# A change to a kernel

A Trainium2 kernel in raw Bass. Each change is traced through the code before it is run; then its result is given, and at the end why.

## The inputs

From the reference program:

~~~python
kernel_name = 'mk_lm_tower_d1_tok_ids1024_r4_519e41'
~~~

The reference program's inputs, by name, type and shape:

~~~text
x: int32 [8, 1024]
L0_tok_emb_table: float32 [64, 179]
L0_tok_proj_w: float32 [77, 2112]
L0_tok_proj_b: float32 [77]
L0_tok_window: float32 [64]
L0_attn_Wq: float32 [256, 256]
L0_attn_bq: float32 [256]
L0_attn_Wk: float32 [256, 256]
L0_attn_bk: float32 [256]
L0_attn_Wv: float32 [256, 256]
L0_attn_bv: float32 [256]
L0_attn_Wo: float32 [256, 256]
L0_attn_bo: float32 [256]
L0_ffn_w_router: float32 [8, 256]
L0_ffn_w_gate: float32 [512, 256]
L0_ffn_w_down: float32 [8, 256, 512]
~~~

## The kernel

This version passes the check below. Parts that the changes do not touch are left out, as marked.

~~~python
import concourse.bass as bass
from concourse import mybir
from contextlib import ExitStack
F32 = mybir.dt.float32
BF16 = mybir.dt.bfloat16
I32 = mybir.dt.int32
U32 = mybir.dt.uint32
ALU = mybir.AluOpType
ACT = mybir.ActivationFunctionType
AX = mybir.AxisListType
B, T, V, D = 8, 1024, 64, 256
P = 128
# ... lines 13 to 17 left out
NH, HD, HALF = 16, 16, 8
GH, NG = 4, 4
NE, HID, CAP = 8, 512, 1280
NTOK = B * T
NTILE = NTOK // P
# ... lines 23 to 30 left out
HEAD_TILES = [
# ... lines 32 to 44 left out
NSTEP = len(HEAD_TILES)
STEPS = NG * NSTEP
TILES_OF_STEP = [4, 4, 4, 4, 2]
TILES_OF_GROUP = sum(TILES_OF_STEP)
def max_banks():
# ... lines 50 to 55 left out
    for i in range(4, NT):
        w = P * (i + 1) - 512
        per = min(GH, 512 // w)
        for h in range(0, GH, per):
# ... lines 60 to 78 stand in the diff
    g, t = divmod(s, NSTEP)
    if g + 1 == NG and not pre:
        return 0, range(0)
    n = sum(TILES_OF_STEP[:t]) + k
# ... lines 83 to 89 stand in the diff
    if t == 3 and s < STEPS:
        out.append((g, 0))
    if t == 1 and (g >= 1 or post):
        out.append((g - 1, 1))
    return out
def copied_in(s, post):
    return turns_of(s + 1, post)
def body_uses(pre, post):
    r = []
# ... lines 99 to 107 stand in the diff
    "pro": [("emb", k) for k in range(4)] + [("xT", k) for k in range(4)] + [("qk", k) for k in QK_ORDER]
    + [("v", k) for k in range(4)] + [("max", NG, m) for m in range(len(MAXB))] + [("mT", NG)],
    "first": body_uses(True, False),
    "mid": body_uses(True, True),
# ... lines 112 to 140 left out
def build(nc, ins, out):
# ... lines 142 to 144 left out
    with top:
        def dram(name, shape, dt):
            return nc.dram_tensor(name, shape, dt, kind="Internal").ap()
        scratch = {
# ... lines 149 to 162 left out
def wait_for(eng, sem, value):
    if not isinstance(value, int) or value > 0:
        eng.wait_ge(sem, value)
def features(nc, scratch, keep, x_frames, pw, window, c_dft, c_ident, c_mask, c_iota):
    ctx = ExitStack()
    with ctx:
        def sb(name, shape, dt=F32):
            return ctx.enter_context(nc.sbuf_tensor(name, shape, dt))
        def sem(name):
            return ctx.enter_context(nc.semaphore(name))
# ... lines 173 to 192 left out
        loaded, consts_in, masks_kept = sem("loaded"), sem("consts_in"), sem("masks_kept")
        zero_set, zero_out = sem("zero_set"), sem("zero_out")
        ids_float, window_on = sem("ids_float"), sem("window_on")
        onehot_made, spectrum_done = sem("onehot_made"), sem("spectrum_done")
        squared, powered, mag_done = sem("squared"), sem("powered"), sem("mag_done")
        z_done, z_copied, z_turned, z_kept = sem("z_done"), sem("z_copied"), sem("z_turned"), sem("z_kept")
        with nc.Block() as block:
            @block.sync
            def _(sp):
                for dst, src in ((xf_i[:], x_frames), (keep["iota"][:], c_iota), (win[:], window),
                                 (dft[:], c_dft), (keep["ident"][:], c_ident)):
                    sp.dma_start(dst, src).then_inc(loaded, 16)
# ... lines 205 to 207 left out
                sp.dma_start(scratch["yslot"][NSLOT:NSLOT + P, :], zero[:]).then_inc(zero_out, 16)
# ... lines 209 to 211 left out
            def _(dve):
# ... lines 213 to 215 left out
                nc.vector.tensor_scalar(dftw[:], dft[:], win[:, 0:1], None, ALU.mult).then_inc(window_on, 1)
                dve.wait_ge(ids_float, 1)
                for n in range(len(groups) + 1):
# ... lines 219 to 227 left out
                    if n >= 1:
                        a, k = groups[n - 1]
                        dve.wait_ge(squared, n)
                        nc.vector.tensor_tensor(power[:, a:a + k, :], square[:, (n - 1) % 2, 0:k, 0:NFREQ],
                                                square[:, (n - 1) % 2, 0:k, NFREQ:W], ALU.add).then_inc(powered, 1)
# ... lines 233 to 274 left out
def attention(nc, scratch, keep, x_tok, emb, pb, wq, bq, wk, bk, wv, bv, wo, bo, wr, c_interp, c_rope):
    ctx = ExitStack()
    with ctx:
        def sb(name, shape, dt=F32):
            return ctx.enter_context(nc.sbuf_tensor(name, shape, dt))
        def sem(name):
            return ctx.enter_context(nc.semaphore(name))
# ... lines 282 to 308 left out
        parts = sb("parts_sb", [P, 2, 3, 2, T // 2], BF16)
# ... lines 310 to 325 left out
        weights_in, ids_in, set_once, e_ready = sem("weights_in"), sem("ids_in"), sem("set_once"), sem("e_ready")
        ring_filled, ring_freed_act, ring_freed_dve = sem("ring_filled"), sem("ring_freed_act"), sem("ring_freed_dve")
        stats_done, aggr_done, rstd_done, normed = ([sem(f"{n}{i}") for i in range(2)] for n in
                                                    ("stats_done", "aggr_done", "rstd_done", "normed"))
        h_out, hp_in, hp_biased, h2_out, xn2_out = sem("h_out"), sem("hp_in"), sem("hp_biased"), sem("h2_out"), sem("xn2_out")
        rot_dve, rot_pool = sem("rot_dve"), sem("rot_pool")
        parts_out = [sem("q_parts_out"), sem("k_parts_out")]
        stack_in = sem("stack_in")
        st_done, exp_done, pv_done, pv_half, pv_freed = (sem("st_done"), sem("exp_done"), sem("pv_done"),
                                                         sem("pv_half"), sem("pv_freed"))
        max_joined, m_hi, m_diff, m_parts, m_rows = (
            sem("max_joined"), sem("m_hi"), sem("m_diff"), sem("m_parts"), sem("m_rows"))
        rec_done, vals_in = sem("rec_done"), sem("vals_in")
        ROT = 10
# ... lines 340 to 343 left out
        def wait_freed(eng, rg, use):
            act_reads, n = rg.freed(use)
            wait_for(eng, ring_freed_act if act_reads else ring_freed_dve, n)
# ... lines 347 to 354 left out
        def filled(eng, rg, use):
            eng.wait_ge(ring_filled, rg.filled(use))
            return ring[rg.at[use] % NB]
        def rotary(eng, ops, rg, b, i, c, buf, rot_sem, start, n):
# ... lines 359 to 362 left out
            if n == 0:
                wait_freed(eng, rg, ("qk", 4 * i + 2 * c + 1))
            if n not in (1, 4):
                wait_for(eng, rot_sem, start + n)
            if n == 6:
                wait_for(eng, parts_out[i], 16 * (2 * b + c))
            eng.nop(nofuse=True)
            if n == 0:
                ins = ops.tensor_tensor(t1, x1, cos, ALU.mult)
            elif n == 1:
                ins = ops.tensor_tensor(t2, x2, sin, ALU.mult)
            elif n == 2:
                ins = ops.tensor_tensor(turned[:, buf, 0, :], t1, t2, ALU.subtract)
            elif n == 3:
                ins = ops.tensor_tensor(t1, x1, sin, ALU.mult)
            elif n == 4:
                ins = ops.tensor_tensor(t2, x2, cos, ALU.mult)
            elif n == 5:
                ins = ops.tensor_tensor(turned[:, buf, 1, :], t1, t2, ALU.add)
            elif n == 6:
                ins = ops.tensor_copy(parts[:, i, 0], turned[:, buf])
            elif n == 7:
                ins = ops.tensor_tensor(both, turned[:, buf], parts[:, i, 0], ALU.subtract)
            elif n == 8:
                ins = ops.tensor_copy(parts[:, i, 1], both)
# ... lines 388 to 397 stand in the diff
            w_rows += [(qk_bias[:, 0, :], bq), (qk_bias[:, 1, :], bk), (rope[:], c_rope),
                       (bv_sb[:], bv.to_broadcast([P, D])), (bo_sb[:], bo.to_broadcast([P, D])),
                       (e_lhs[V:KE, :], c_interp), (e_rhs[0:V, 0:DEMB], emb),
                       (e_rhs[KE - 1:KE, DEMB:D], pb)]
            sp.wait_ge(set_once, 1)
            for dst, src in w_rows:
                sp.dma_start(dst, src).then_inc(weights_in, 16)
            def rows_of(name, b):
                return scratch[name][bass.ds(b * T, T), :].rearrange("(t p) d -> p t d", p=P)
            def load_ids(rg, b):
                wait_for(sp, ring_filled, rg.start[0])
                sp.nop(nofuse=True)
                sp.dma_start(ids, x_tok[bass.ds(b, 1), :].to_broadcast([V, T])).then_inc(ids_in, 16)
            def store_h(rg, b):
# ... lines 412 to 426 stand in the diff
                        sp.wait_ge(parts_out[i], 16 * 2 * (b + 1))
                        sp.nop(nofuse=True)
                wait_for(sp, st_done, b * NTILES + (g - 1) * TILES_OF_GROUP)
                sp.nop(nofuse=True)
                for row, term, n in ((0, 0, 3), (3, 1, 2), (5, 2, 1)):
                    for i, buf in enumerate((qs, ks)):
                        terms = (slice(0, n), slice(term, term + 1))[i]
                        src = scratch["parts"][bass.ds(b, 1), i, terms, :, g * GH:(g + 1) * GH, :]
# ... lines 435 to 441 left out
            def load_hp(b):
                wait_for(sp, h2_out, 16 * b)
                sp.nop(nofuse=True)
                sp.wait_ge(h_out, 16 * (b + 1))
                sp.nop(nofuse=True)
                sp.dma_start(hp[:], rows_of("h", b)).then_inc(hp_in, 16)
            def store_h2(rg, b):
                wait_freed(sp, rg, ("wo", 3))
                sp.nop(nofuse=True)
                sp.dma_start(rows_of("h2", b), hp[:]).then_inc(h2_out, 16)
            def store_xn2(b):
                sp.wait_ge(normed[1], NT * (b + 1))
                sp.nop(nofuse=True)
                sp.dma_start(rows_of("xn2", b), xn[:]).then_inc(xn2_out, 16)
            def body(b, rg, pre, post):
                stacks(b, 1)
                if pre:
                    load_ids(rg, b + 1)
                if post:
                    load_hp(b - 1)
                if pre:
                    store_h(rg, b + 1)
                shift_rows(rg, 1)
# ... lines 465 to 480 stand in the diff
                    shift_rows(rg, NG)
# ... lines 482 to 489 stand in the diff
            with sp.Fori(1, B - 1) as b:
                body(b, Ring("mid", b), True, True)
            body(B - 1, Ring("last", B - 1), False, True)
# ... lines 493 to 498 left out
            sp.wait_ge(m_rows, 16 * NG * B)
            sp.wait_ge(stack_in, 16 * LOADS * NG * B)
        @block.gpsimd
        def _(pool):
            pool.wait_ge(weights_in, 16 * N_W)
            def copy_values(rg, b, g):
                if rg:
                    wait_freed(pool, rg, ("v", 3))
                wait_for(pool, pv_done, (b - 1) * STEPS + (g + 1) * NSTEP)
                pool.nop(nofuse=True)
                nc.gpsimd.tensor_copy(vals[:, :, g * GH:(g + 1) * GH, 0:HD],
                                      vnext[:, :, g * GH:(g + 1) * GH, :]).then_inc(vals_in, 1)
            def turn_k(rg, b):
                for n in range(ROT):
                    rotary(pool, nc.gpsimd, rg, b, 1, 0, 1, rot_pool, ROT * b, n)
            def add_bias(b):
                pool.wait_ge(hp_in, 16 * (b + 1))
                nc.gpsimd.tensor_tensor(hp[:], hp[:], bo_sb[:].unsqueeze(1).to_broadcast([P, NT, D]),
                                        ALU.add).then_inc(hp_biased, 1)
# ... lines 518 to 535 left out
        def _(act):
            def evac(rg, use, b):
                name, k = use
                src = filled(act, rg, use)[:]
                if name == "emb":
# ... lines 541 to 544 left out
                    nc.scalar.activation(h[:, 2 * k:2 * k + 2, :].rearrange("p t d -> p (t d)"), src,
                                         ACT.Copy).then_inc(ring_freed_act, 1)
# ... lines 547 to 550 left out
                else:
                    nc.scalar.activation(xnT[:, :, 256 * k:256 * (k + 1)], src.rearrange("p (c t) -> p c t", c=2),
                                         ACT.Copy).then_inc(ring_freed_act, 1)
            def exps(b, s, k, done):
                t = s % NSTEP
# ... lines 556 to 558 left out
                dst = probs[:, s % 2, k, :] if t < NSTEP - 1 else probs[:, s % 2, 2 * k:2 * k + 2, 0:512]
                src = st[done % 2][:] if t < NSTEP - 1 else st[done % 2][:].rearrange("p (h q) -> p h q", h=2)
                nc.scalar.activation(dst, src, ACT.Exp, scale=SCALE).then_inc(exp_done, 1)
            def copy_sums(b, g, half):
                if g < 0:
                    b, g = b - 1, NG - 1
                if half == 0:
                    act.wait_ge(pv_half, b * NG + g + 1)
                else:
                    act.wait_ge(pv_done, b * STEPS + (g + 1) * NSTEP)
                wait_for(act, rec_done, 2 * NG * b + 2 * g + half - 1)
                nc.scalar.activation(sums[:, half, :], pv[:], ACT.Copy).then_inc(pv_freed, 1)
            def body(b, rg, pre, post):
                done = 0
                for s in range(STEPS):
                    for k in range(TILES_OF_STEP[s % NSTEP]):
                        exps(b, s, k, done)
                        done += 1
# ... lines 577 to 582 stand in the diff
            act.wait_ge(weights_in, 16 * N_W)
            rg = Ring("pro")
            for name in ("emb", "xT"):
                for k in range(4):
                    evac(rg, (name, k), 0)
            for k in QK_ORDER:
                evac(rg, ("qk", k), 0)
            body(0, Ring("first"), True, False)
            with act.Fori(1, B - 1) as b:
# ... lines 592 to 599 left out
        def _(dve):
# ... lines 601 to 636 left out
            def normalise(rg, b, f, tiles):
                if tiles[0] == 0:
                    wait_for(dve, xn2_out, 16 * (b - 2 if f == 0 else b))
                    wait_for(dve, ring_filled, rg.filled(("xT", 3)) if f and ("xT", 3) in rg.at else rg.start[0])
                    dve.nop(nofuse=True)
                for t in tiles:
                    nc.vector.tensor_scalar(xn[:, t, :], (h, hp)[f][:, t, :], mv[:, f, t, 0:1], rstd[:, f, 0, t:t + 1],
                                            ALU.subtract, ALU.mult).then_inc(normed[f], 1)
# ... lines 645 to 650 left out
            def maxima(rg, g, m):
                i, k0, w, heads, part = MAXB[m]
                src = filled(dve, rg, ("max", g, m))[:, 0:w * len(heads)].rearrange("p (h k) -> p h k", k=w)
                dst = mx[:, i, heads[0]:heads[-1] + 1] if part == 0 else mx2[:, i - 4, heads[0]:heads[-1] + 1]
                nc.vector.tensor_reduce(dst, src, AX.X, ALU.max).then_inc(ring_freed_dve, 1)
            def shift(rg, b, g):
                at = NG * b + g + 1
                wait_freed(dve, rg, ("max", g, len(MAXB) - 1))
                nc.vector.tensor_tensor(mx[:, 4:8, :], mx[:, 4:8, :], mx2[:], ALU.max).then_inc(max_joined, 1)
                dve.wait_ge(max_joined, at)
                nc.vector.tensor_copy(mparts[:, 0].rearrange("p h i -> p i h"), mx[:]).then_inc(m_hi, 1)
                dve.wait_ge(m_hi, at)
                nc.vector.tensor_tensor(mrest[:], mx[:], mparts[:, 0].rearrange("p h i -> p i h"),
                                        ALU.subtract).then_inc(m_diff, 1)
                dve.wait_ge(m_diff, at)
                nc.vector.tensor_copy(mparts[:, 1].rearrange("p h i -> p i h"), mrest[:]).then_inc(m_parts, 1)
                bank = filled(dve, rg, ("mT", g))
                wait_for(dve, m_rows, 16 * (NG * b + g))
                nc.vector.tensor_copy(mT[:], bank[0:64, 0:64].bitcast(BF16)).then_inc(ring_freed_dve, 1)
            def scale_half(rg, b, g, half):
# ... lines 671 to 675 left out
                nc.vector.reciprocal(rec[:], src[:, :, :, HD:HD + 1]).then_inc(rec_done, 1)
                dve.wait_ge(rec_done, 2 * NG * b + 2 * g + half + 1)
                dst = attn[:, 4 * half:4 * half + 4, g * GH * HD:(g + 1) * GH * HD]
                nc.vector.tensor_tensor(dst.rearrange("p t (h v) -> p t h v", h=GH), src[:, :, :, 0:HD],
                                        rec[:].to_broadcast([P, 4, GH, HD]), ALU.mult).then_inc(ring_freed_dve, 1)
            def read(rg, use, b):
                name, k = use
                bank = filled(dve, rg, use)
                if name == "v":
                    if k == 0:
                        wait_for(dve, vals_in, NG * b)
                    nc.vector.tensor_tensor(vnext[:, 2 * k:2 * k + 2], bank[:].rearrange("p (t h v) -> p t h v", t=2, h=NH),
                                            bv_sb[:].rearrange("p (h v) -> p h v", h=NH).unsqueeze(1)
                                            .to_broadcast([P, 2, NH, HD]), ALU.add).then_inc(ring_freed_dve, 1)
                elif name == "wo":
                    if k == 0:
                        dve.wait_ge(hp_biased, b + 1)
                    nc.vector.tensor_tensor(hp[:, 2 * k:2 * k + 2, :], bank[:].rearrange("p (t d) -> p t d", t=2),
                                            hp[:, 2 * k:2 * k + 2, :], ALU.add).then_inc(ring_freed_dve, 1)
                else:
                    nc.vector.tensor_copy(keep["logits"][:, bass.ds(b * NT, NT), :].rearrange("p t e -> p (t e)"),
                                          bank[:, 0:NT * NE]).then_inc(ring_freed_dve, 1)
            def between(rg, b, s, k, pre, post):
                if pre:
                    if (s, k) == (0, 3):
                        embedding_operands(b + 1)
                    if s == 2:
# ... lines 703 to 710 stand in the diff
                if post:
                    if s == 7:
# ... lines 713 to 731 stand in the diff
            rg = Ring("pro")
            embedding_operands(0)
            norm_stats(rg, 0, 0, range(NT))
            deviation(0, 0)
            normalise(rg, 0, 0, range(NT))
            for n in range(2 * ROT):
                dve_rotary(dve, rg, 0, n // ROT, n % ROT)
            for k in range(4):
                read(rg, ("v", k), 0)
            for n in range(2 * ROT, 3 * ROT):
                dve_rotary(dve, rg, 0, n // ROT, n % ROT)
            for m in range(len(MAXB)):
                maxima(rg, NG, m)
            shift(rg, -1, NG)
            body(0, Ring("first"), True, False)
            with dve.Fori(1, B - 1) as b:
# ... lines 748 to 758 left out
        def _(pe):
# ... lines 760 to 810 left out
            def max_bank(rg, b, g, m):
                i, k0, w, heads, part = MAXB[m]
                bank = take(pe, rg, ("max", g, m))
                if m == 0:
                    pe.wait_ge(stack_in, 16 * LOADS * (NG * b + g + 1))
# ... lines 816 to 823 left out
            def max_turn(rg, b, g):
                bank = take(pe, rg, ("mT", g))
                pe.wait_ge(m_parts, NG * b + g + 1)
                pe.nop(nofuse=True)
                nc.tensor.transpose(bank[0:64, 0:64].bitcast(BF16), mparts[:].rearrange("p s h i -> p (s h i)"),
                                    identb).then_inc(ring_filled, 1)
            def score_tile(b, s, k, done):
                g, t = divmod(s, NSTEP)
                if t == 0 and k == 0:
                    pe.wait_ge(m_rows, 16 * (NG * b + g + 1))
# ... lines 834 to 856 left out
            def sum_step(b, s, part):
                g, t = divmod(s, NSTEP)
                if part == 0:
                    pe.wait_ge(exp_done, b * NTILES + TILES_OF_GROUP * g + sum(TILES_OF_STEP[:t + 1]))
                    if t == 0:
                        pe.wait_ge(vals_in, NG * b + g + 1)
                        wait_for(pe, pv_freed, 2 * NG * b + 2 * g)
                    if PV_ORDER[t][0]:
                        sum_pieces(s, 0).then_inc(pv_half if t == 1 else pv_done, 1)
                elif PV_ORDER[t][1]:
                    if t == 1:
                        pe.wait_ge(pv_freed, 2 * NG * b + 2 * g + 1)
                    sum_pieces(s, 1).then_inc(pv_done, 1)
            def turn_half(rg, b, g, half):
                bank = take(pe, rg, ("turn", g, half))
                if g < 0:
                    b, g = b - 1, NG - 1
                pe.wait_ge(pv_freed, 2 * NG * b + 2 * g + half + 1)
# ... lines 875 to 877 left out
            def body(b, rg, pre, post):
                done = 0
                for s in range(STEPS):
                    tiles = TILES_OF_STEP[s % NSTEP]
                    for k in range(tiles):
                        score_tile(b, s, k, done)
                        done += 1
# ... lines 885 to 890 stand in the diff
                                sum_step(*at, 0)
                            if k == (2 if tiles > 2 else 1):
                                sum_step(*at, 1)
                        for m in ms[2:]:
# ... lines 895 to 902 stand in the diff
            for name in ("emb", "xT"):
                for k in range(4):
                    extra(rg, (name, k), 0)
            for k in QK_ORDER:
# ... lines 907 to 909 left out
            for m in range(len(MAXB)):
                max_bank(rg, -1, NG, m)
            max_turn(rg, -1, NG)
            body(0, Ring("first"), True, False)
            with pe.Fori(1, B - 1) as b:
# ... lines 915 to 923 left out
def experts(nc, scratch, keep, wg, wd, out):
    ctx = ExitStack()
    with ctx:
        def sb(name, shape, dt=F32):
            return ctx.enter_context(nc.sbuf_tensor(name, shape, dt))
        def sem(name):
            return ctx.enter_context(nc.semaphore(name))
        def psum(name):
            return ctx.enter_context(nc.psum_tensor(name, [P, 512], F32))
        N = NTILE
        logits = keep["logits"]
        route = {n: sb("r_" + n, [P, N, NE]) for n in
                 ("l", "g", "t", "eq", "sel", "pre", "pos", "ex", "ex2", "first", "second", "e")}
        one = {n: sb("o_" + n, [P, N]) for n in ("mx", "sum", "rs", "n0", "v2", "need", "va", "vb", "wden")}
        slot_f = sb("slot_f", [P, N, 2])
        slot = sb("slot", [P, N, 2], I32)
        weight = sb("weight", [P, N, 2])
        selb = sb("selb", [P, N, NE], BF16)
# ... lines 942 to 945 left out
        slot_hl = sb("slot_hl", [P, 2, N, 2], I32)
        slot_hlf = sb("slot_hlf", [P, 2, N, 2])
        place_hot = sb("place_hot", [P, 2, TG, 2, P], BF16)
        tile_hot = sb("tile_hot", [P, 2, TG, 2, 3, NC], BF16)
        token_f = sb("token_f", [P, 2, NC])
        token = sb("token", [P, NC], I32)
        c_rows = keep["iota"][:, V + 2 + NE:V + 2 + NE + P]
        NX = 4
        idx = sb("idx", [P, NX, 2], I32)
        NXS = 5
        xidx = sb("xidx", [P, NXS, 2], I32)
        wg_sb = sb("wg_sb", [P, 2, HID])
        wd_sb = sb("wd_sb", [P, 2, 4, D])
        UN = 2
        NU = CAP // (UN * P)
        xs = sb("xs", [P, NXS, UN, D])
        xT = sb("xT", [P, 2, 2, UN * P])
        eneg = sb("eneg", [P, 2, 2, 512])
        hT = sb("hT", [P, 2, 4, UN * P])
        ys = sb("ys", [P, 2, UN * D])
        ya = sb("ya", [P, NX, D])
        yb = sb("yb", [P, NX, D])
        hh = sb("hh", [P, NX, D])
        oo = sb("oo", [P, NX, D])
        wcol = sb("wcol", [P, NX, 2])
        tb = [psum(f"tb{i}") for i in range(2)]
        hbk = [psum(f"hbk{i}") for i in range(4)]
        yb_ = [psum(f"ybk{i}") for i in range(2)]
        w_in, tri_done, route_step = sem("w_in"), sem("tri_done"), sem("route_step")
        exp_out = sem("exp_out")
        hot_made, hot_used = sem("hot_made"), sem("hot_used")
        idx_set = sem("idx_set")
        wd_in = [sem(f"wd_in{i}") for i in range(2)]
        xs_in = [sem(f"xs_in{i}") for i in range(NXS)]
        x_turned, xT_made, hid_done, e_done, r_done, h_made = (sem("x_turned"), sem("xT_made"), sem("hid_done"),
                                                              sem("e_done"), sem("r_done"), sem("h_made"))
        d_done = sem("d_done")
        y_done, y_copied = sem("y_done"), sem("y_copied")
        y_out = [sem(f"y_out{i}") for i in range(2)]
        gidx_set = sem("gidx_set")
        ya_in = [sem(f"ya_in{i}") for i in range(NX)]
        hh_in = [sem(f"hh_in{i}") for i in range(NX)]
        mixed, half_mixed, wcol_set = sem("mixed"), sem("half_mixed"), sem("wcol_set")
        o_out = [sem(f"o_out{i}") for i in range(NX)]
        count = [0]
        marks = {}
        block = ctx.enter_context(nc.Block())
        n_units = NE * NU
        def copy_out(act, pair, m):
            n = pair * (2 * NU) + m
            act.wait_ge(y_done, n + 1)
            wait_for(act, y_out[m % 2], 16 * (pair * NU + m // 2))
            nc.scalar.activation(ys[:, m % 2, :], yb_[m % 2][:], ACT.Copy).then_inc(y_copied, 1)
        def store_y(sp, pair, m):
            n = pair * (2 * NU) + m
            wait_for(sp, y_copied, n + 1)
            sp.dma_start(scratch["yslot"][bass.ds(n * UN * P, UN * P), :].rearrange("(t p) d -> p t d", p=P),
                         ys[:, m % 2, :].rearrange("p (t d) -> p t d", t=UN)).then_inc(y_out[m % 2], 16)
        @block.vector
        def _(dve):
# ... lines 1006 to 1009 left out
            def wide(a):
                return a[:].unsqueeze(2).to_broadcast([P, N, NE])
# ... lines 1012 to 1019 left out
            step(v.tensor_reduce(o["n0"][:], r["eq"][:], AX.X, ALU.add))
            step(v.scalar_tensor_tensor(r["t"][:], r["eq"][:], -1e4, r["l"][:], ALU.mult, ALU.add))
            step(v.tensor_reduce(o["v2"][:], r["t"][:], AX.X, ALU.max))
            step(v.tensor_scalar(o["n0"][:], o["n0"][:], 1.5, None, ALU.is_lt))
            step(v.tensor_tensor(o["v2"][:], o["v2"][:], o["n0"][:], ALU.mult))
# ... lines 1025 to 1033 left out
            step(v.tensor_tensor(r["pre"][:], r["pre"][:], wide(o["need"]), ALU.is_lt))
# ... lines 1035 to 1080 left out
            for gr in range(N // TG):
# ... lines 1082 to 1091 left out
                v.tensor_scalar(hot[:, :, :, 1, :], hot[:, :, :, 0, :], keep["iota"][:, V:V + 1], None,
                                ALU.mult).then_inc(hot_made, 1)
                v.tensor_tensor(hot[:, :, :, 2, :], hot[:, :, :, 0, :],
                                c_rows[:, ts].unsqueeze(2).unsqueeze(3).to_broadcast([P, TG, 2, NC]),
                                ALU.mult).then_inc(hot_made, 1)
            dve.wait_ge(hot_used, N // TG)
            sums = hbk[0][:, 0:2 * NC].rearrange("p (k c) -> p k c", k=2)
            step(v.tensor_scalar(token_f[:, 1, :], sums[:, 1, :], float(P), None, ALU.mult))
            step(v.tensor_tensor(token_f[:, 0, :], sums[:, 0, :], token_f[:, 1, :], ALU.add))
            step(v.tensor_copy(token[:], token_f[:, 0, :]))
            marks["tokens"] = count[0]
            def expert_pair(pair):
                for m in range(2 * NU):
                    n = pair * (2 * NU) + m
                    wait_for(dve, x_turned, n + 1)
                    if m >= 2:
                        wait_for(dve, hid_done, 2 * n - 2)
                    v.tensor_copy(xT[:, m % 2].rearrange("p c t -> p (c t)"), tb[m % 2][:]).then_inc(xT_made, 1)
                    for f in range(2):
                        e_, d_ = eneg[:, f, 0, :], eneg[:, f, 1, :]
                        dve.wait_ge(e_done, 2 * n + f + 1)
                        wait_for(dve, h_made, 2 * n + f - 1) if m else wait_for(dve, h_made, 2 * n)
                        v.tensor_scalar(d_, e_, 1.0, None, ALU.add).then_inc(d_done, 1)
                        dve.wait_ge(d_done, 2 * n + f + 1)
                        v.reciprocal(d_, d_).then_inc(r_done, 1)
                        wait_for(dve, r_done, 2 * n + f + 1)
                        if m >= 2:
                            wait_for(dve, y_done, n - 1)
                        v.tensor_tensor(hT[:, m % 2, 2 * f:2 * f + 2, :].rearrange("p f t -> p (f t)"),
                                        hbk[2 * (m % 2) + f][:], d_, ALU.mult).then_inc(h_made, 1)
            expert_pair(0)
            with dve.Fori(1, NE // 2) as pair:
                expert_pair(pair)
            def tile_group(q):
                for i in range(NX):
                    n = q * NX + i
                    dve.wait_ge(ya_in[i], 32 * (q + 1))
                    dve.wait_ge(hh_in[i], 16 * (q + 1))
                    wait_for(dve, o_out[i], 16 * q)
                    v.tensor_copy(wcol[:, i, :], weight[:, bass.ds(n, 1), :].rearrange("p t k -> p (t k)")
                                  ).then_inc(wcol_set, 1)
                    dve.wait_ge(wcol_set, n + 1)
                    v.scalar_tensor_tensor(hh[:, i, :], ya[:, i, :], wcol[:, i, 0:1], hh[:, i, :],
                                           ALU.mult, ALU.add).then_inc(half_mixed, 1)
                    dve.wait_ge(half_mixed, n + 1)
                    v.scalar_tensor_tensor(oo[:, i, :], yb[:, i, :], wcol[:, i, 1:2], hh[:, i, :],
                                           ALU.mult, ALU.add).then_inc(mixed, 1)
            tile_group(0)
            with dve.Fori(1, N // NX) as q:
                tile_group(q)
        @block.scalar
        def _(act):
            act.wait_ge(route_step, marks["logits"])
            nc.scalar.activation(route["e"][:], route["l"][:], ACT.Exp).then_inc(exp_out, 1)
            def expert_pair(pair):
                for m in range(2 * NU):
                    n = pair * (2 * NU) + m
                    for f in range(2):
                        act.wait_ge(hid_done, 2 * n + f + 1)
                        wait_for(act, r_done, 2 * n + f - 1) if m else wait_for(act, r_done, 2 * n)
                        nc.scalar.activation(eneg[:, f, 0, :], hbk[2 * (m % 2) + f][:], ACT.Exp,
                                             scale=-1.0).then_inc(e_done, 1)
                    if m >= 1:
                        copy_out(act, pair, m - 1)
                copy_out(act, pair, 2 * NU - 1)
            expert_pair(0)
            with act.Fori(1, NE // 2) as pair:
                expert_pair(pair)
        @block.tensor
        def _(pe):
            pe.wait_ge(route_step, marks["chosen"])
            for k in range(2):
                nc.tensor.matmul(tb[k][:], keep["b16"][:, 3 + k, :], selb[:].rearrange("p t e -> p (t e)"),
                                 start=True, stop=True).then_inc(tri_done, 1)
            pe.wait_ge(w_in, 16)
            for gr in range(N // TG):
                pe.wait_ge(hot_made, 3 * (gr + 1))
                for t in range(TG):
                    for k in range(2):
                        mm = nc.tensor.matmul(hbk[0][:, 0:2 * NC], place_hot[:, gr % 2, t, k, :],
                                              tile_hot[:, gr % 2, t, k, 1:3, :].rearrange("p a c -> p (a c)"),
                                              start=(gr == 0 and t == 0 and k == 0),
                                              stop=(gr == N // TG - 1 and t == TG - 1 and k == 1))
                mm.then_inc(hot_used, 1)
            pe.wait_ge(route_step, marks["tokens"])
            def out_rows(pair, m):
                n = pair * (2 * NU) + m
                wait_for(pe, h_made, 2 * n + 2)
                if m % NU == 0:
                    pe.wait_ge(wd_in[m // NU], 16 * (pair + 1))
                wait_for(pe, y_copied, n - 1) if m >= 2 else wait_for(pe, y_copied, pair * (2 * NU))
# ... lines 1183 to 1186 left out
                mm.then_inc(y_done, 1)
            def expert_pair(pair):
                for m in range(2 * NU):
                    n = pair * (2 * NU) + m
                    pe.wait_ge(xs_in[m % NXS], 32 * (pair * 2 + m // NXS + 1))
                    wait_for(pe, xT_made, n - 1) if m >= 2 else wait_for(pe, xT_made, pair * (2 * NU))
# ... lines 1193 to 1196 left out
                    mm.then_inc(x_turned, 1)
                    pe.wait_ge(xT_made, n + 1)
                    wait_for(pe, h_made, 2 * n - 2) if m >= 2 else wait_for(pe, h_made, pair * (4 * NU))
                    for f in range(4):
# ... lines 1201 to 1204 left out
                        if f % 2:
                            mm.then_inc(hid_done, 1)
# ... lines 1207 to 1210 left out
            with pe.Fori(1, NE // 2) as pair:
                expert_pair(pair)
        @block.sync
        def _(sp):
            sp.dma_start(wg_sb[:], wg).then_inc(w_in, 16)
            def expert_pair(pair):
                for m in range(2 * NU):
                    n = pair * (2 * NU) + m
                    if m % NU == 0:
                        e = m // NU
                        wait_for(sp, y_done, pair * (2 * NU))
                        sp.dma_start(wd_sb[:, e], wd[bass.ds(pair * 2 + e, 1)].rearrange("o p f d -> (o p) f d")
# ... lines 1223 to 1225 left out
                for m in range(2 * NU - 3, 2 * NU):
                    store_y(sp, pair, m)
            expert_pair(0)
            with sp.Fori(1, NE // 2) as pair:
                expert_pair(pair)
            for i in range(2):
                sp.wait_ge(y_out[i], 16 * (n_units // 2))
            def tile_group(q):
                for i in range(NX):
                    n = q * NX + i
                    wait_for(sp, mixed, q * NX)
                    sp.dma_start(hh[:, i, :], scratch["h2"][bass.ds(n * P, P), :]).then_inc(hh_in[i], 16)
                for i in range(NX):
                    n = q * NX + i
                    sp.wait_ge(mixed, n + 1)
                    sp.dma_start(out[bass.ds(n * P, P), :], oo[:, i, :]).then_inc(o_out[i], 16)
            tile_group(0)
            with sp.Fori(1, N // NX) as q:
                tile_group(q)
            for i in range(NX):
                sp.wait_ge(o_out[i], 16 * (N // NX))
        @block.gpsimd
        def _(pool):
            pool.wait_ge(route_step, marks["tokens"])
            def expert_pair(pair):
                for m in range(2 * NU):
                    n = pair * (2 * NU) + m
                    wait_for(pool, x_turned, n - NXS + 1) if m >= NXS else wait_for(pool, x_turned, pair * (2 * NU))
                    pool.nop(nofuse=True)
                    nc.gpsimd.tensor_copy(xidx[:, m % NXS, :], token[:, bass.ds(n * UN, UN)]).then_inc(idx_set, 1)
                    pool.wait_ge(idx_set, n + 1)
                    pool.nop(nofuse=True)
                    for t in range(UN):
                        nc.gpsimd.indirect_dma_start(
                            xs[:, m % NXS, t, :], None, scratch["xn2"],
                            bass.IndirectOffsetOnAxis(xidx[:, m % NXS, t:t + 1].bitcast(U32), 0)
                            ).then_inc(xs_in[m % NXS], 16)
            expert_pair(0)
            with pool.Fori(1, NE // 2) as pair:
                expert_pair(pair)
            for i in range(2):
                pool.wait_ge(y_out[i], 16 * (n_units // 2))
            def tile_group(q):
                for i in range(NX):
                    n = q * NX + i
                    wait_for(pool, ya_in[i], 32 * q)
                    pool.nop(nofuse=True)
                    nc.gpsimd.tensor_copy(idx[:, i, :], slot[:, bass.ds(n, 1), :].rearrange("p t k -> p (t k)")
                                          ).then_inc(gidx_set, 1)
                for i in range(NX):
                    n = q * NX + i
                    pool.wait_ge(gidx_set, n + 1)
                    wait_for(pool, mixed, q * NX)
                    pool.nop(nofuse=True)
                    for k, dst in enumerate((ya, yb)):
                        nc.gpsimd.indirect_dma_start(
                            dst[:, i, :], None, scratch["yslot"],
                            bass.IndirectOffsetOnAxis(idx[:, i, k:k + 1].bitcast(U32), 0)).then_inc(ya_in[i], 16)
            tile_group(0)
            with pool.Fori(1, N // NX) as q:
                tile_group(q)
# ... lines 1287 to 1342 left out
~~~

## The check

Each version is built for the chip and then run in the instruction-level simulator with its race detector on. The run must end, and the outputs must be finite and agree with the reference within bounds. A version can fail by a data race, a semaphore race, a deadlock, NaN or inf, wrong values, a read of memory that it has not written, or a refusal by the build. The simulator fills memory that was never written with NaN and refuses most reads of bytes that still belong to an earlier tile.

## Change 1, to the kernel above

~~~diff
--- before.py
+++ after.py
@@ -60,19 +60,20 @@
             out.append((i, 512, w, list(range(h, h + per)), 1))
     return out
 MAXB = max_banks()
-MAX_FROM, MAX_TILES = 2, 13
+MAX_FROM, MAX_TILES = 3, 12
 def max_quota(tile_no):
     if tile_no < MAX_FROM:
         return 0
     return min(len(MAXB), -(-(tile_no + 1 - MAX_FROM) * len(MAXB) // MAX_TILES))
 POST_USES = {(2, k): [("aT", k)] for k in range(4)} | {(3, k): [("wo", k)] for k in range(4)} \
     | {(11, k): [("x2T", k)] for k in range(4)} | {(12, 0): [("logit", 0)]}
-QK_ORDER = (4, 5, 0, 1, 2, 3, 6, 7)
+QK_ORDER = (4, 5, 0, 1, 6, 7, 2, 3)
 PRE_USES = {(1, k): [("emb", k)] for k in range(4)} | {(6, k): [("xT", k)] for k in range(4)} \
     | {(7 + k // 4, k % 4): [("qk", QK_ORDER[k])] for k in range(8)} \
     | {(9, k): [("v", 2 * k), ("v", 2 * k + 1)] for k in range(2)}
 ROTARY = dict(zip([(s, k) for s in range(8, 14) for k in range(TILES_OF_STEP[s % NSTEP])],
-                  [2, 2, 1, 1, 2, 2, 2, 2, 2, 1, 1, 1, 1, 1, 1, 1, 1, 1, 2, 1, 1, 1]))
+                  [2, 2, 1, 1, 3, 2, 2, 2, 2, 1, 1, 1, 1, 1, 1, 1, 1, 1, 1, 1, 1, 1]))
+STORES = {(10, 0): (0, 0), (11, 0): (1, 0), (12, 0): (1, 1), (14, 0): (0, 1)}
 def extra_uses(s, k, pre, post):
     return (PRE_USES.get((s, k), []) if pre else []) + (POST_USES.get((s, k), []) if post else [])
 def max_range(s, k, pre):
@@ -83,7 +84,7 @@
     return g + 1, range(max_quota(n - 1) if n else 0, max_quota(n))
 def max_turned(s, k, pre):
     g, t = divmod(s, NSTEP)
-    return g + 1 if (t, k) == (NSTEP - 1, 0) and (g + 1 < NG or pre) else None
+    return g + 1 if (t, k) == (NSTEP - 1, 1) and (g + 1 < NG or pre) else None
 def turns_of(s, post):
     g, t = divmod(s, NSTEP)
     out = []
@@ -99,9 +100,10 @@
     for s in range(STEPS):
         for k in range(TILES_OF_STEP[s % NSTEP]):
             g, ms = max_range(s, k, pre)
-            r += [("max", g, m) for m in ms] + extra_uses(s, k, pre, post)
+            r += [("max", g, m) for m in ms]
             if max_turned(s, k, pre) is not None:
                 r.append(("mT", max_turned(s, k, pre)))
+            r += extra_uses(s, k, pre, post)
         r += [("turn", g, half) for g, half in turns_of(s, post)]
     return r
 SEGMENTS = {
@@ -388,10 +390,19 @@
             else:
                 ins = ops.tensor_tensor(parts[:, i, 2], both, parts[:, i, 1], ALU.subtract)
             ins.then_inc(rot_sem, 1)
-        DVE_ROT = [(0, 0), (0, 1), (1, 1)]
+        DVE_ROT = [(0, 0), (1, 1), (0, 1)]
         def dve_rotary(dve, rg, b, turn, n):
             i, c = DVE_ROT[turn]
             rotary(dve, nc.vector, rg, b, i, c, 0, rot_dve, ROT * (3 * b + turn), n)
+        def store_parts(eng, b, i, c):
+            if (i, c) == (1, 0):
+                eng.wait_ge(rot_pool, ROT * (b + 1))
+            else:
+                eng.wait_ge(rot_dve, ROT * (3 * b + DVE_ROT.index((i, c)) + 1))
+            eng.nop(nofuse=True)
+            dst = scratch["parts"][bass.ds(b, 1), i, :, :, :, c * 512:(c + 1) * 512]
+            eng.dma_start(dst.rearrange("o s (f d) h t -> (d h) (o s f) t", f=2),
+                          parts[:, i].rearrange("p s f t -> p (s f) t")).then_inc(parts_out[i], 16)
         @block.sync
         def _(sp):
             w_rows = [(w_sb[:], w) for w_sb, w in ((wq_sb, wq), (wk_sb, wk), (wv_sb, wv), (wo_sb, wo), (wr_sb, wr))]
@@ -412,15 +423,6 @@
                 wait_freed(sp, rg, ("emb", 3))
                 sp.nop(nofuse=True)
                 sp.dma_start(rows_of("h", b), h[:]).then_inc(h_out, 16)
-            def store_parts(b, i, c):
-                if (i, c) == (1, 0):
-                    sp.wait_ge(rot_pool, ROT * (b + 1))
-                else:
-                    sp.wait_ge(rot_dve, ROT * (3 * b + DVE_ROT.index((i, c)) + 1))
-                sp.nop(nofuse=True)
-                dst = scratch["parts"][bass.ds(b, 1), i, :, :, :, c * 512:(c + 1) * 512]
-                sp.dma_start(dst.rearrange("o s (f d) h t -> (d h) (o s f) t", f=2),
-                             parts[:, i].rearrange("p s f t -> p (s f) t")).then_inc(parts_out[i], 16)
             def stacks(b, g):
                 if g == 0:
                     for i in range(2):
@@ -465,16 +467,10 @@
                 if post:
                     store_h2(rg, b - 1)
                 stacks(b, 2)
-                if pre:
-                    store_parts(b + 1, 0, 0)
                 shift_rows(rg, 2)
                 stacks(b, 3)
                 if post:
                     store_xn2(b - 1)
-                if pre:
-                    store_parts(b + 1, 1, 0)
-                    store_parts(b + 1, 0, 1)
-                    store_parts(b + 1, 1, 1)
                 shift_rows(rg, 3)
                 if pre:
                     stacks(b + 1, 0)
@@ -482,8 +478,8 @@
             rg = Ring("pro")
             load_ids(rg, 0)
             store_h(rg, 0)
-            for i, c in ((0, 0), (1, 0), (0, 1), (1, 1)):
-                store_parts(0, i, c)
+            for i, c in ((0, 0), (1, 0), (1, 1), (0, 1)):
+                store_parts(sp, 0, i, c)
             stacks(0, 0)
             shift_rows(rg, NG)
             body(0, Ring("first"), True, False)
@@ -577,6 +573,8 @@
                         if k == 1:
                             for g, half in copied_in(s, post):
                                 copy_sums(b, g, half)
+                        if pre and (s, k) in STORES:
+                            store_parts(act, b + 1, *STORES[s, k])
                         for use in extra_uses(s, k, pre, post):
                             if by_act(use):
                                 evac(rg, use, b + 1 if (s, k) in PRE_USES else b - 1)
@@ -703,8 +701,8 @@
                         norm_stats(rg, b + 1, 0, (2 * k, 2 * k + 1))
                     if (s, k) == (4, 1):
                         deviation(b + 1, 0)
-                    if s == 5 and k < 2:
-                        normalise(rg, b + 1, 0, range(4 * k, 4 * k + 4))
+                    if s == 5:
+                        normalise(rg, b + 1, 0, (2 * k, 2 * k + 1))
                     n = sum(ROTARY[t] for t in ROTARY if t < (s, k))
                     for m in range(n, n + ROTARY.get((s, k), 0)):
                         dve_rotary(dve, rg, b + 1, m // ROT, m % ROT)
@@ -713,19 +711,19 @@
                         norm_stats(rg, b - 1, 1, (2 * k, 2 * k + 1))
                     if (s, k) == (9, 1):
                         deviation(b - 1, 1)
-                    if s == 10 and k < 2:
-                        normalise(rg, b - 1, 1, range(4 * k, 4 * k + 4))
+                    if s == 10:
+                        normalise(rg, b - 1, 1, (2 * k, 2 * k + 1))
             def body(b, rg, pre, post):
                 for s in range(STEPS):
                     for k in range(TILES_OF_STEP[s % NSTEP]):
                         g, ms = max_range(s, k, pre)
                         for m in ms:
                             maxima(rg, g, m)
+                        if max_turned(s, k, pre) is not None:
+                            shift(rg, b, max_turned(s, k, pre))
                         for use in extra_uses(s, k, pre, post):
                             if not by_act(use):
                                 read(rg, use, b + 1 if (s, k) in PRE_USES else b - 1)
-                        if max_turned(s, k, pre) is not None:
-                            shift(rg, b, max_turned(s, k, pre))
                         between(rg, b, s, k, pre, post)
                     for g, half in turns_of(s, post):
                         scale_half(rg, b, g, half)
@@ -885,6 +883,8 @@
                         g, ms = max_range(s, k, pre)
                         for m in ms[:2]:
                             max_bank(rg, b, g, m)
+                        if max_turned(s, k, pre) is not None:
+                            max_turn(rg, b, max_turned(s, k, pre))
                         if s >= 1 or post:
                             at = (b, s - 1) if s else (b - 1, STEPS - 1)
                             if k == 1:
@@ -895,8 +895,6 @@
                             max_bank(rg, b, g, m)
                         for use in extra_uses(s, k, pre, post):
                             extra(rg, use, b + 1 if (s, k) in PRE_USES else b - 1)
-                        if max_turned(s, k, pre) is not None:
-                            max_turn(rg, b, max_turned(s, k, pre))
                     for g, half in turns_of(s, post):
                         turn_half(rg, b, g, half)
             rg = Ring("pro")
~~~

### Trace

1. The diff, hunk by hunk.
- `MAX_FROM, MAX_TILES` go to 3, 12: this sets which tiles take ring banks for the maxima.
- `QK_ORDER` swaps the pairs (2,3) and (6,7); `ROTARY` shifts one operation from (13,0) to (9,0); the new table `STORES` places stores of `parts` at (10,0), (11,0), (12,0), (14,0).
- `max_turned` moves from k = 0 to k = 1 of the last step; `body_uses` puts "mT" before the extra uses.
- `DVE_ROT` becomes (0,0), (1,1), (0,1). `store_parts` takes an engine argument and moves out of the sync block.
- Sync body: four stores leave. Sync prologue: the order becomes (0,0), (1,0), (1,1), (0,1).
- ACT body: it issues the four stores after `exps` and `copy_sums`, with `parts_out`, `rot_dve` and `rot_pool`.
- DVE: `normalise` works in pairs of tiles; `shift` comes before the extra reads. PE: `max_turn` comes before the sums and the extras.

2. Ring order for "mT". Does each engine agree with `body_uses`? The list is max, mT, extras. PE at (9,1) has no max left: `max_quota` is full once tile_no + 1 − 3 = 12, so at tile 14, and (9,1) is tile 17. PE then runs `max_turn`, the sums (no ring use), then the extras "v" 2 and 3. DVE runs `shift`, then `read`. The three orders match.

3. `normalise` in pairs. Step 5 has t = 0, so 4 tiles, k = 0..3, giving tiles (0,1) to (6,7). The first-tile waits hang on `tiles[0] == 0`, true only at k = 0. `normed` still gains 8 per batch. Step 10 also has 4 tiles. This closes.

4. Rotary counts. The tiles of steps 8 to 13 are 4, 2, 4, 4, 4, 4 = 22, and the list has 22 entries summing to 6 + 5 + 7 + 4 + 4 + 4 = 30 = 3 × `ROT`. Operations by slot:
- (8,0): 0,1; (8,1): 2,3; (8,2): 4; (8,3): 5
- (9,0): 6,7,8; (9,1): 9,10
- (10,0): 11,12; (10,1): 13,14; (10,2): 15,16; (10,3): 17
- (11,0): 18; (11,1): 19; step 12: 22 to 25; step 13: 26 to 29.

5. Store (0,0), by ACT at (10,0): it waits `rot_dve >= 30*(b+1) + 10`, met after operation 9 at DVE (9,1). That is an earlier slot, so no stall of substance.

6. Reuse of `parts[:, 1]`. Operation 16 is turn 1, n = 6, and `DVE_ROT[1]` is now (1, 1). The line is `wait_for(eng, parts_out[i], 16 * (2 * b + c))`. In the first body (b = 0, rotating batch 1), i = 1 and c = 1, the value is 16 × 3 = 48. The prologue's stores (1,0) and (1,1) bring `parts_out[1]` to 32. The third increment of 16 can only come from store (1,0) of batch 1. So DVE stops in `between` at (10,2) until that store has landed. Where is it issued?

7. `STORES[(11, 0)]` is (1, 0). ACT issues it after `exps(b, 11, 0, done)`, which reads the score bank of tile (11,0) after PE has written it. (The wait lines in `exps` are left out; the exponential cannot precede its scores.) So DVE at (10,2) waits for ACT at (11,0), and that waits for PE at `score_tile(b, 11, 0, ...)`. Can PE get there without DVE?

8. PE's path runs through (10,3). Step 10 is g = 2, t = 0, so the tile number n is k, and `max_range` gives group 3 the range `max_quota(n-1)` to `max_quota(n)`. At (10,2) n = 2 is below 3, so there is none. At (10,3) the range is 0 to ceil(len(MAXB)/12).

9. Length of `MAXB`. The printed loop gives, for i = 4..7, w = 128, 256, 384, 512 and `per` 4, 2, 1, 1: 1 + 2 + 4 + 4 = 11 entries of part 1. The lines before it are left out, but the part-0 entries are bounded from below. Each entry has a single i and width w × heads within 512 columns. Rows 4..7 need their first 512 keys, 1 head a bank: 16. Rows 0..3 have widths 128 to 512: 11. That makes 38, and ceil(38/12) = 4. So at (10,3) PE must fill four ring banks: `ms[:2]`, then `ms[2:]`.

10. How many ring banks are there? The Trainium skill's PSUM page gives 8 banks of 2 KiB per partition, 512 fp32 each. `st[done % 2][:]` is read as "(h q)" into a destination of 2 × 512 columns, so each of two `st` tensors holds 1024 fp32 = 2 banks: 4 banks. A cross-check: 4 heads × 36 causal blocks × 128 columns = 18432 = 18 × 1024, and `TILES_OF_GROUP` is 18. `pv` is matmul output and takes at least one bank. `NB` is therefore at most 3; its own line is left out, but 8 − 4 − 1 bounds it.

11. Does PE block at the fourth? The last ring uses before it are "v" 2 and 3 at (9,1), and turns_of(9) and turns_of(10) are empty (t = 4 and t = 0). Even with every earlier use freed, three max banks fill the ring, and the fourth lands on the bank of the first by `ring[rg.at[use] % NB]`. That bank is freed only by DVE's `maxima(rg, 3, 0)`, whose `tensor_reduce` carries `.then_inc(ring_freed_dve, 1)`. DVE runs it at (10,3), after `between` at (10,2). The body of `take` is not printed, but overwriting an unread bank would be no escape, since the passing ring keeps its `freed` counts for this.

12. The cycle. DVE at (10,2) waits for `parts_out[1]` = 48. ACT would issue that store at (11,0) but waits for the scores of tile (11,0). PE is at (10,3), waiting for a bank that DVE frees at (10,3). Does another engine break it? Sync no longer stores `parts` in the body, and Pool raises `rot_pool` but does not store `parts`. No printed line offers a way out.

13. Was this cycle there before? `DVE_ROT` then had (1,1) as turn 2, so its n = 6 was operation 26, at (13,0) or near it. The store (1,0) was issued by sync after `stacks(b, 3)`, whose wait `st_done >= b*NTILES + 36` is met once the scores of step 9 are done. Both ends have moved the wrong way.

14. Other places, briefly. Operation 26 is now (0,1), n = 6, at (13,0), waiting for store (0,0) from (10,0): earlier, closed. Store (1,1) at ACT (12,0) waits for operation 19 at DVE (11,1), an earlier slot. Store (0,1) at (14,0) waits for operation 29 at (13,3). Each `parts_out[i]` still gets c = 0 before c = 1. `stacks(b + 1, 0)` waits for 32 per batch, which covers both stores.

15. Weighing. The wait cycle of step 12 holds on every schedule, already in the first body, and rests on counts (4 banks wanted, at most 3 held) drawn from printed lines. No race or wrong value is met before it. The forecast is a deadlock in step 10 of batch 0.

Verdict before the run: it deadlocks (chance of passing: 4 in 100).

### Result

The version deadlocked.

~~~text
DeadlockException: Deadlock detected!
simulate(): machine quiescent with 40 timeline(s) still parked — deadlock:
  core 0 I-1183: parked on SemWait { wait: SyncWait { sync_type: semaphore, id: 141, ant_name: Some("st_done"), wait_mode: sem_ge_imm, wait_value: Some(41), wait_reg: None }, receive_overhead_ns: 4 }
  core 0 I-2629: parked on SemWait { wait: SyncWait { sync_type: semaphore, id: 139, ant_name: Some("k_parts_out"), wait_mode: sem_ge_imm, wait_value: Some(48), wait_reg: None }, receive_overhead_ns: 11 }
  core 0 I-5438: parked on SemWait { wait: SyncWait { sync_type: semaphore, id: 122, ant_name: Some("ring_freed_dve"), wait_mode: sem_ge_imm, wait_value: Some(129), wait_reg: None }, receive_overhead_ns: 29 }
~~~

## Trying a fix

Step 12 found it: `k_parts_out` 48 is DVE's wait at (10,2), `st_done` 41 (36 + 4 + 1) is ACT's at (11,0), and `ring_freed_dve` 129 is likely PE's at (10,3). The fault is the `STORES` key (11, 0): store (1,0) must precede DVE's operation 16.

~~~diff
--- before.py
+++ after.py
@@ -74,5 +74,5 @@
 ROTARY = dict(zip([(s, k) for s in range(8, 14) for k in range(TILES_OF_STEP[s % NSTEP])],
                   [2, 2, 1, 1, 3, 2, 2, 2, 2, 1, 1, 1, 1, 1, 1, 1, 1, 1, 1, 1, 1, 1]))
-STORES = {(10, 0): (0, 0), (11, 0): (1, 0), (12, 0): (1, 1), (14, 0): (0, 1)}
+STORES = {(10, 0): (0, 0), (10, 1): (1, 0), (12, 0): (1, 1), (14, 0): (0, 1)}
 def extra_uses(s, k, pre, post):
     return (PRE_USES.get((s, k), []) if pre else []) + (POST_USES.get((s, k), []) if post else [])
~~~

Of PE, ACT at (10,1) needs only scores and sums that PE reaches without new ring banks, so the store does not depend on anything that PE does at (10,3), where it needs DVE. The other stores already follow their producers and precede the next writer. The new risk is ACT waiting for `rot_pool`: Pool's body is left out, though K's turn likely needs only banks evacuated in step 7. A second fault hidden in later steps or batches remains possible. Chance of passing: 83 in 100.

The patched version passed the check.

The pass confirms that moving only store (1,0) to (10,1) ends the circle. This cures the fault: `MAX_TILES` stays at 12, ACT still issues all four stores, and no further wait is added. ACT's wait for `rot_pool` merely comes three tiles earlier. Calling Pool's wait harmless rested on its left-out body; the pass shows no deadlock there. The patched version was not run on a chip.

## Why change 1 failed

The rule is in the code: each engine meets its waits in program order, so ACT must reach a store before anything that needs DVE past the wait for that store.

Before the change, (1, 1) was DVE's last turn, and its n = 6 came at (13,0). Sync's own queue issued store (1,0), so it was not queued behind ACT's exponential of tile (11,0).

A chip would hang too, since the Trainium skill's page on hangs lists unsatisfiable semaphore waits as a cause.

The trace in hindsight. The forecast was right, by the real cause. Steps 6 to 12 decided it. Step 9 inferred `MAXB` = 38 although its first lines are left out, and step 10 bounded `NB` at 3 without its line. The message bears both out. DVE's frees before the awaited one are 4 + 38 + 1 in the prologue, 2 × 39 for groups 1 and 2, 4 for "v" and 3 for turns: 128. The 129th belongs to the first bank of group 3, so a ring asked for four banks in (10,3) holds at most three. The failing run stopped before (11,0), so it did not test the later stores of step 14 or, with `post` false, the step-10 `normalise` of step 3. The patched version ran through these and passed.

To carry over. When a store moves to another engine's queue, or the operation that waits for it moves earlier, list what that queue must finish before the store, and check whether any of it needs something, here a ring bank, that the waiting engine gives only after that wait. For a ring, count the banks wanted in one slot against its depth.
